# A change to a kernel

A Trainium2 kernel in raw Bass. Each change is traced through the code before it is run; then its result is given, and at the end why.

## The inputs

The reference program's inputs, by name, type and shape:

~~~text
x: float32 [32, 64, 256]
ctx_2048: float32 [32, 64, 256]
L0_attn_Wq: float32 [256, 256]
L0_attn_bq: float32 [256]
L0_attn_Wk: float32 [256, 256]
L0_attn_bk: float32 [256]
L0_attn_Wv: float32 [256, 256]
L0_attn_bv: float32 [256]
L0_xattn_W_q: float32 [64, 64]
L0_xattn_W_k: float32 [64, 64]
L0_xattn_W_v: float32 [64, 64]
L0_xattn_W_o: float32 [64, 64]
L0_ffn_gate_kernel: float32 [256, 8]
L0_ffn_w0_kernel: float32 [8, 256, 512]
L0_ffn_w1_kernel: float32 [8, 256, 512]
L0_ffn_wo_kernel: float32 [8, 512, 256]
~~~

## The kernel

This version passes the check below. Parts that the changes do not touch are left out, as marked.

~~~python
import concourse.bass as bass
from concourse import mybir
from contextlib import ExitStack
F32 = mybir.dt.float32
I32 = mybir.dt.int32
U32 = mybir.dt.uint32
F32R = mybir.dt.float32r
BF16 = mybir.dt.bfloat16
ALU = mybir.AluOpType
ACT = mybir.ActivationFunctionType
AX = mybir.AxisListType.X
NT = 16
D = 256
NE = 8
MLP = 512
CAP = 2048 + 128
NS = 39
RW = 260
SPLIT0, SPLIT, LAT = 20.0, 3.0, 0.15
PARTS = (("v", 0.6), ("p", 0.8), ("v", 0.4), ("t", 0.5), ("a", 0.5), ("t", 2.6), ("v", 1.1), ("p", 1.7), ("t", 1.05),
         ("v", 1.3), ("p", 1.2), ("a", 0.5), ("v", 0.6), ("t", 1.85), ("v", 0.6), ("t", 0.25), ("v", 0.3), ("v", 0.6),
         ("p", 0.8), ("v", 0.35), ("t", 1.3), ("a", 1.4), ("a", 1.4), ("t", 0.95), ("v", 1.3), ("a", 0.55), ("v", 0.6),
         ("t", 1.85), ("v", 0.5), ("p", 0.7), ("t", 0.9), ("v", 0.35), ("v", 0.6), ("p", 0.8), ("v", 0.35), ("t", 0.25),
         ("a", 0.3), ("t", 0.15), ("v", 0.1))
NEED = {2: ((2, 3),), 4: ((1, 5),), 6: ((2, 8), (2, 7), (3, 13)), 7: ((1, 8),), 9: ((1, 12),), 12: ((2, 13),),
        14: ((2, 14), (2, 15), (2, 16)), 19: ((4, 29),), 20: ((3, 23),), 21: ((1, 23),), 22: ((3, 27),),
        24: ((2, 24), (1, 26)), 26: ((2, 27),), 28: ((2, 28), (2, 30)), 36: ((1, 37),)}
GROUPS = ((0, 4), (4, 4), (8, 3), (11, 3), (14, 2))
NTOK = 2048
NEG4 = -4.0e9
EPS = 1e-5
C_ID, C_ROLL, C_UNROLL, C_LTRI, C_ONES = 0, 128, 256, 384, 512
C_MASK8, C_CAUSAL, C_REV, C_EBASE, C_LE, C_EIDX, C_PIDX, C_MHALF = 640, 648, 680, 688, 696, 760, 768, 769
CW = 770
W_QK, W_X, W_G, W_B = 0, 1024, 1536, 1552
WW = 1556
class Eng:
    def __init__(self, eng, sem):
        self.e, self.sem, self.n, self.seen = eng, sem, 0, {}
    def wait(self, *tags):
        for t in tags:
            if t is None:
                continue
            if isinstance(t, list):
                self.wait(*t)
                continue
            sem, val = t
            if self.seen.get(sem.name, 0) < val:
                self.e.wait_ge(sem, val)
                self.seen[sem.name] = val
    def done(self, ins):
        self.n += 1
        ins.then_inc(self.sem, 1)
        return (self.sem, self.n)
class Banks:
    def __init__(self, tensor):
        self.t, self.idle, self.last = tensor, list(range(8)), [None] * 8
    def take(self, eng):
        b = self.idle.pop(0)
        eng.wait(self.last[b])
        return b, self.t[:, b, :]
    def free(self, b, *tags):
        self.last[b] = list(tags)
        self.idle.append(b)
def bc(ap, axis, n):
    a = ap.unsqueeze(axis)
    shape = list(a.shape)
    shape[axis] = n
    return a.broadcast_to(shape)
def program(nc, x, ctx, wpack, cpack, ipack, bvrow, w0, w1, wo, out):
    es = ExitStack()
    with es:
        def sb(name, shape, dt=F32):
            return es.enter_context(nc.sbuf_tensor(name, shape, dt))
        def sem(name):
            return es.enter_context(nc.semaphore(name))
        XS = nc.dram_tensor("xs_scratch", (NE * CAP, RW), F32, kind="Internal").ap()
        WS_LO = nc.dram_tensor("lo_scratch", (3, 128, NE * 1024), BF16, kind="Internal").ap()
        PS = es.enter_context(nc.psum_tensor("ps", [128, 8, 512], F32))
        banks = Banks(PS)
        XF = sb("XF", [128, NT * D])
        X = XF[:, :].rearrange("p (i d) -> p i d", i=NT)
        CTX = sb("CTX", [128, 3, D])
        CP = sb("CP", [128, CW])
        IP = sb("IP", [128, 17], I32)
        WP = sb("WP", [128, WW])
        WH = [sb(n, [128, NE * 1024], F32R) for n in ("WH0", "WH1", "WHO")]
        FA = sb("FA", [128, 4096])
        FB = sb("FB", [128, 4096])
        WL = [t[:, :].bitcast(BF16) for t in (FA, FB, XF)]
        STG = sb("STG", [128, 3, 512])
        KBDF = FA[:, 0:2048]
        KBD = KBDF.rearrange("p (c h n) -> p c h n", c=2, h=8)
        QK = FA[:, 2048:3072].rearrange("p (r j n) -> p r j n", r=2, j=4)
        XT = FA[:, 3072:3584].rearrange("p (c n) -> p c n", c=4)
        WPV = FA[:, 3584:4096].rearrange("p (k m) -> p k m", k=2)
        S1 = FB[:, 0:512]
        BV = FB[:, 512:768]
        PT = FB[:, 1024:2048].rearrange("p (r n) -> p r n", r=2)
        VA = FB[:, 2048:2864].rearrange("p (r h d) -> p r h d", r=3, h=16)
        XN = FB[:, 2864:3376].rearrange("p (r d) -> p r d", r=2)
        OS = FB[:, 3376:3888].rearrange("p (r h d) -> p r h d", r=2, h=16)
        ST = sb("ST", [128, 6])
        MV = sb("MV", [128, NT, 3, 2])
        RS = sb("RS", [128, NT, 3, 2])
        M1 = sb("M1", [128, 2, 16])
        RD = sb("RD", [128, 2, 16])
        XN2F = sb("XN2F", [128, 4 * D])
        XN2 = XN2F[:, :].rearrange("p (r d) -> p r d", r=4)
        QT2 = sb("QT2", [128, 2, 128])
        KB2F = sb("KB2F", [128, 1024])
        KB2 = KB2F[:, :].rearrange("p (c h e) -> p c h e", c=4, h=4)
        VA2F = sb("VA2F", [128, 3 * 528])
        VA2 = VA2F[:, :].rearrange("p (r s h d) -> p r s h d", r=3, s=2, h=8)
        S2 = sb("S2", [128, 512])
        M2 = sb("M2", [128, 2, 8])
        PT2 = sb("PT2", [128, 2, 512])
        RD2 = sb("RD2", [128, 2, 8])
        AOF = sb("AOF", [128, 2 * D])
        AO = AOF[:, :].rearrange("p (r d) -> p r d", r=2)
        XA = sb("XA", [128, 8, RW])
        XT3 = sb("XT3", [128, 2, 128])
        L = sb("L", [128, NT, 8])
        G = sb("G", [128, 2, 11, 4, 8])
        G1 = sb("G1", [128, len(GROUPS), 6, 4])
        TE = sb("TE", [128, 48])
        WS = sb("WS", [128, 2, 4])
        ACC = sb("ACC", [128, NT + 1, 8])
        IDX = sb("IDX", [128, 2, NT], U32)
        TB = sb("TB", [128, 24, 8])
        TL = sb("TL", [128, 64])
        TI = sb("TI", [128, 4, 8], I32)
        TAB = sb("TAB", [128, 2], I32)
        PADROW = XA[:, 7, :]
        XG = VA2F[:, 0:6 * RW].rearrange("p (r n) -> p r n", r=6)
        XH = sb("XH", [128, 2, 128], F32R)
        XL = sb("XL", [128, 2, 128], F32R)
        GH = sb("GH", [128, 4, 128], F32R)
        GL = sb("GL", [128, 4, 128], F32R)
        XB = AOF[:, 0:128].bitcast(BF16).rearrange("p (k n) -> p k n", k=2)
        GB = AOF[:, 128:384].bitcast(BF16).rearrange("p (k n) -> p k n", k=4)
        SG = PT2
        GG = XN2F[:, :].rearrange("p (r n) -> p r n", r=2)
        Y = CTX
        def flat(ap):
            return ap.rearrange("p k n -> p (k n)")
        PE = Eng(nc.tensor, sem("s_pe"))
        AC = Eng(nc.scalar, sem("s_act"))
        DV = Eng(nc.vector, sem("s_dve"))
        PO = Eng(nc.gpsimd, sem("s_pool"))
        SP = Eng(nc.sync, sem("s_sp"))
        v, a, p, t_, s = nc.vector, nc.scalar, nc.gpsimd, nc.tensor, nc.sync
        T = {}
        def load(name, dst, src):
            q = sem("d_" + name)
            s.dma_start(dst, src).then_inc(q, 16)
            T[name] = (q, 16)
        def old(name, i):
            return T[name, i] if i is not None and i >= 0 else None
        def cp(c, n):
            return CP[:, c:c + n]
        ident, roll, unroll = cp(C_ID, 128), cp(C_ROLL, 128), cp(C_UNROLL, 128)
        xv = x.rearrange("(g j p) d -> g p j d", p=128, j=4)
        cv = ctx.rearrange("(i p) d -> i p d", p=128)
        load("x0", X[:, 0:4, :], xv[0])
        load("cp", CP[:, :], cpack)
        load("wp", WP[:, :], wpack[:, 0:WW])
        load("wv", FA[:, 3584:4096], wpack[:, WW:WW + 512])
        load("bv", BV[0:1, :], bvrow)
        for i in range(3):
            load(f"ctx{i}", CTX[:, i, :], cv[i])
        load("ip", IP[:, :], ipack)
        for g in range(1, 4):
            load(f"x{g}", X[:, 4 * g:4 * g + 4, :], xv[g])
        T["va1"] = PO.done(p.memset(VA[:, :, :, 16:17], 1.0))
        T["va2"] = PO.done(p.memset(VA2[:, :, :, :, 32:33], 1.0))
        T["kb2"] = PO.done(p.memset(KB2[:, :, :, :], 0.0))
        T["acc", -1] = PO.done(p.memset(ACC[:, 0, :], 0.0))
        T["xa0"] = PO.done(p.memset(XA[:, :, 256:RW], 0.0))
        T["pad0"] = PO.done(p.memset(PADROW[:, 0:256], 0.0))
        PO.wait(T["ip"], T["pad0"], T["xa0"])
        T["pad"] = PO.done(p.tensor_copy(PADROW[:, 259:260].bitcast(I32), IP[:, 16:17]))
        q_pad = sem("q_pad")
        q_out = [sem(f"q_out{i}") for i in range(NT)]
        AC.wait(T["pad"])
        a.dma_start(XS.rearrange("(e r) n -> r e n", e=NE)[0:128], bc(PADROW, 1, NE)).then_inc(q_pad, 16)
        a.dma_start(out[NTOK:NTOK + 128, :], PADROW[:, 0:D]).then_inc(q_pad, 16)
        T["padded"] = (q_pad, 32)
        PE.wait(T["cp"], T["bv"])
        b, bk = banks.take(PE)
        tag = PE.done(t_.matmul(bk[:, 0:D], CP[0:1, C_ONES:C_ONES + 128], BV[0:1, :], start=True, stop=True))
        DV.wait(tag)
        T["bvb"] = DV.done(v.tensor_copy(BV[:, :], bk[:, 0:D]))
        banks.free(b, T["bvb"])
        aggr = [None]
        def ln_stats(i, k, *deps):
            DV.wait(aggr[0], *deps)
            tag = DV.done(v.bn_stats(ST[:, :], X[:, i, :]))
            DV.wait(tag)
            aggr[0] = tag = DV.done(v.bn_aggr(MV[:, i, k, :], ST[:, :]))
            yield
            PO.wait(tag, T["cp"])
            tag = PO.done(p.tensor_scalar(RS[:, i, k, 0:1], MV[:, i, k, 1:2], EPS, None, ALU.add))
            PO.wait(tag)
            T["rs", i, k] = PO.done(p.tensor_tensor(RS[:, i, k, 1:2], RS[:, i, k, 0:1], cp(C_MHALF, 1), ALU.pow))
            yield
        def normed(dst, i, k, *deps):
            DV.wait(T["rs", i, k], *deps)
            return DV.done(v.tensor_scalar(dst, X[:, i, :], MV[:, i, k, 0:1], RS[:, i, k, 1:2],
                                           ALU.subtract, ALU.mult))
        def a0(i):
            yield from ln_stats(i, 0, T[f"x{i // 4}"])
        def a1(i):
            T["xn", i] = normed(XN[:, i % 2, :], i, 0, old("tr", i - 2))
            yield
        def a2(i):
            xn = XN[:, i % 2, :]
            b, bk = banks.take(PE)
            PE.wait(T["xn", i], T["cp"])
            for c, (k, m) in enumerate(((0, ident), (1, ident), (0, roll), (1, roll))):
                ins = t_.transpose(bk[:, c * 128:(c + 1) * 128], xn[:, k * 128:(k + 1) * 128], m)
            T["tr", i] = PE.done(ins)
            yield
            AC.wait(T["tr", i], old("qkv", i - 1))
            T["xt", i] = AC.done(a.copy(flat(XT), bk))
            banks.free(b, T["xt", i])
            yield
        def a3(i):
            xt, r = XT, i % 2
            PE.wait(T["xt", i], T["wp"], T["wv"])
            b, bk = banks.take(PE)
            for j in range(4):
                c = j % 2
                for k in range(2):
                    o = W_QK + k * 512 + (j // 2) * 256 + c * 128
                    ins = t_.matmul(bk[:, j * 128:(j + 1) * 128], WP[:, o:o + 128], xt[:, 2 * c + k, :],
                                    start=(k == 0), stop=(k == 1))
            qk = PE.done(ins)
            b2, bk2 = banks.take(PE)
            for c in range(2):
                for k in range(2):
                    ins = t_.matmul(bk2[:, c * 128:(c + 1) * 128], xt[:, 2 * c + k, :], WPV[:, k, c * 128:(c + 1) * 128],
                                    start=(k == 0), stop=(k == 1))
            T["qkv", i] = PE.done(ins)
            yield
            DV.wait(qk, T["wp"], old("s1", i - 2), old("kbd", i - 2))
            T["qk", i] = DV.done(v.tensor_tensor(QK[:, r, :, :], bk.rearrange("p (j n) -> p j n", j=4),
                                                 bc(WP[:, W_B:W_B + 4], 2, 128), ALU.add))
            banks.free(b, T["qk", i])
            DV.wait(T["qkv", i], T["bvb"], T["va1"], old("pv", i - 3))
            T["va", i] = DV.done(v.tensor_tensor(VA[:, i % 3, :, 0:16],
                                                 bk2[:, 0:D].rearrange("p (h d) -> p h d", h=16),
                                                 BV[:, :].rearrange("p (h d) -> p h d", h=16), ALU.add))
            banks.free(b2, T["va", i])
            yield
            PO.wait(T["qk", i], T["cp"], old("s1", i - 1))
            for c in range(2):
                T["kbd", i] = PO.done(p.tensor_tensor(KBD[:, c, :, :], bc(QK[:, r, 2 + c, :], 1, 8),
                                                      bc(cp(C_MASK8, 8), 2, 128), ALU.mult))
            yield
        def a4(i):
            r = i % 2
            b, bk = banks.take(PE)
            PE.wait(T["qk", i], T["kbd", i])
            for c in range(2):
                for w in range(4):
                    ins = t_.matmul(bk[32 * w:32 * w + 32, c * 256:(c + 1) * 256], QK[:, r, c, 32 * w:32 * w + 32],
                                    KBD[:, c, :, 32 * w:32 * w + 32], start=True, stop=True)
            T["s1", i] = PE.done(ins)
            yield
            s1 = S1.rearrange("p (h k) -> p h k", h=16)
            DV.wait(T["s1", i], old("pt", i - 1))
            tag = DV.done(v.tensor_tensor(s1, bk.rearrange("p (h k) -> p h k", h=16),
                                          bc(cp(C_CAUSAL, 32), 1, 16), ALU.add))
            banks.free(b, tag)
            DV.wait(tag, old("sub", i - 1))
            tag = DV.done(v.tensor_reduce(M1[:, r, :], s1, AX, ALU.max))
            yield
            PO.wait(tag)
            T["sub", i] = PO.done(p.tensor_tensor(s1, s1, bc(M1[:, r, :], 2, 32), ALU.subtract))
            yield
            AC.wait(T["sub", i])
            T["exp", i] = AC.done(a.activation(S1, S1, ACT.Exp, scale=0.25))
            yield
        def a5(i):
            DV.wait(T["exp", i], old("pv", i - 2))
            T["pt", i] = DV.done(v.transpose(PT[:, i % 2, :], S1))
            yield
        def a6(i):
            r = i % 2
            b, bk = banks.take(PE)
            PE.wait(T["pt", i], T["va", i])
            for h in range(16):
                for w in range(4):
# ... lines 295 to 299 left out
            o = bk[:, 0:272].rearrange("p (h d) -> p h d", h=16)
            DV.wait(T["pv", i], old("os", i - 2))
            tag = DV.done(v.reciprocal(RD[:, r, :], o[:, :, 16]))
            DV.wait(tag, old("perm", i - 2), old("x2a", i - 2))
# ... lines 304 to 306 left out
        def a7(i):
# ... lines 308 to 312 left out
            yield
            PO.wait(T["os", i], T["xn", i])
            T["x2a", i] = PO.done(p.tensor_tensor(X[:, i, 0:128], X[:, i, 0:128],
                                                  OS[:, r, 0:8, :].rearrange("p h d -> p (h d)"), ALU.add))
            DV.wait(T["perm", i], T["xn", i])
            tag = DV.done(v.tensor_tensor(X[:, i, 128:256], X[:, i, 128:256], bk[:, 0:128], ALU.add))
            banks.free(b, tag)
            yield
            yield from ln_stats(i, 1, tag, T["x2a", i])
        def a8(i):
            T["xn2", i] = normed(XN2[:, i % 4, :], i, 1, old("df", i - 4))
            yield
        def a9(i):
            r = i % 2
            xn2 = XN2[:, i % 4, :]
            PE.wait(T["xn2", i], T[f"ctx{i}"], T["wp"])
            b, bk = banks.take(PE)
            for c in range(2):
                t_.matmul(bk[:, 256 + c * 128:256 + (c + 1) * 128], CTX[:, i % 3, c * 128:(c + 1) * 128],
                          WP[:, W_X + 128:W_X + 256], start=True, stop=True)
            for c in range(2):
                ins = t_.matmul(bk[:, c * 128:(c + 1) * 128], xn2[:, c * 128:(c + 1) * 128],
                                WP[:, W_X:W_X + 128], start=True, stop=True)
            qk2 = PE.done(ins)
            b2, bk2 = banks.take(PE)
            v2 = PE.done(t_.matmul(bk2[:, 0:256], WP[:, W_X + 256:W_X + 384], CTX[:, i % 3, :],
                                   start=True, stop=True))
            T["qkv2", i] = v2
            yield
            AC.wait(qk2, T["kb2"], old("s2", i - 1))
            T["qt2", i] = AC.done(a.copy(QT2[:, :, :].rearrange("p c n -> p (c n)"), bk[:, 0:256]))
            for h in range(4):
                q = slice(32 * h, 32 * h + 32)
                T["kbd2", i] = AC.done(a.copy(KB2[q, :, h, :],
                                              bk[q, 256:512].rearrange("p (cb e) -> p cb e", cb=4)))
            banks.free(b, T["kbd2", i])
            yield
            AC.wait(v2, T["va2"], old("pv2", i - 3))
            AC.done(a.copy(VA2[:, i % 3, 0, :, 0:32], bk2[:, 0:256].rearrange("p (h d) -> p h d", h=8)))
            for w in range(4):
                o = 32 * (w ^ 1)
                T["vv2", i] = AC.done(a.copy(VA2[32 * w:32 * w + 32, i % 3, 1, :, 0:32],
                                             bk2[o:o + 32, 0:256].rearrange("p (h d) -> p h d", h=8)))
            banks.free(b2, T["vv2", i])
            yield
        def b0(i):
            r = i % 2
            b, bk = banks.take(PE)
            PE.wait(T["qt2", i], T["kbd2", i])
            for c in range(2):
                for bb in range(2):
                    ins = t_.matmul(bk[64 * bb:64 * bb + 64, c * 256:(c + 1) * 256],
                                    QT2[:, c, 64 * bb:64 * bb + 64],
                                    KB2[:, 2 * c + bb, :, :].rearrange("p h e -> p (h e)"), start=True, stop=True)
            T["s2", i] = PE.done(ins)
            yield
            sv = bk.rearrange("p (h e) -> p h e", h=8)
            DV.wait(T["s2", i], old("sub2", i - 2))
            tag = DV.done(v.tensor_reduce(M2[:, r, :], sv, AX, ALU.max))
            DV.wait(tag, old("pt2", i - 1))
            T["sub2", i] = DV.done(v.tensor_tensor(S2[:, :].rearrange("p (h e) -> p h e", h=8), sv,
                                                   bc(M2[:, r, :], 2, 64), ALU.subtract))
            banks.free(b, T["sub2", i])
            yield
            AC.wait(T["sub2", i])
            T["exp2", i] = AC.done(a.activation(S2[:, :], S2[:, :], ACT.Exp, scale=32.0 ** -0.5))
            yield
        def b1(i):
            DV.wait(T["exp2", i], old("pv2", i - 2))
            T["pt2", i] = DV.done(v.transpose(PT2[:, i % 2, :], S2[:, :]))
            yield
        def b2(i):
            r = i % 2
            b, bk = banks.take(PE)
            PE.wait(T["pt2", i], T["vv2", i])
            for h in range(8):
                for e2 in range(2):
                    for w in range(4):
                        q = slice(32 * w, 32 * w + 32)
                        ins = t_.matmul(bk[q, h * 33:(h + 1) * 33],
                                        PT2[q, r, h * 64 + e2 * 32:h * 64 + e2 * 32 + 32],
# ... lines 394 to 403 left out
            yield
            PO.wait(T["ao", i])
            T["df", i] = PO.done(p.tensor_tensor(AO[:, r, :], XN2[:, i % 4, :], AO[:, r, :], ALU.subtract))
            yield
# ... lines 408 to 421 left out
        def b4(i):
            T["xn3", i] = normed(XA[:, i % 8, 0:D], i, 2, old("scat", owner(i - 8)), T["xa0"],
                                     T["padded"] if i == 7 else None)
            yield
        def b5(i):
            b, bk = banks.take(PE)
            PE.wait(T["xn3", i])
            for k in range(2):
                ins = t_.transpose(bk[:, k * 128:(k + 1) * 128], XA[:, i % 8, k * 128:(k + 1) * 128], ident)
            tag = PE.done(ins)
            yield
            AC.wait(tag, old("lg", i - 1))
            T["xt3", i] = AC.done(a.copy(flat(XT3[:, :, :]), bk[:, 0:256]))
            banks.free(b, T["xt3", i])
            yield
        def b6(i):
            b, bk = banks.take(PE)
            PE.wait(T["xt3", i])
            for k in range(2):
                ins = t_.matmul(bk[:, 0:8], XT3[:, k, :], WP[:, W_G + 8 * k:W_G + 8 * k + 8],
                                start=(k == 0), stop=(k == 1))
            T["lg", i] = PE.done(ins)
            yield
            DV.wait(T["lg", i])
            T["l", i] = DV.done(v.tensor_copy(L[:, i, :], bk[:, 0:8]))
            banks.free(b, T["l", i])
            yield
        q_sc = [sem(f"q_sc{g}") for g in range(len(GROUPS))]
        def dv(ins_waits, make):
            DV.wait(*ins_waits)
            return DV.done(make())
        def owner(i):
            return next((g for g, (o, n) in enumerate(GROUPS) if o <= i < o + n), None)
        def chosen(lg, m, eq, c, r, sel, n, dep):
            yield "v", 0.1
            tag = dv([dep], lambda: v.tensor_reduce(m, lg, AX, ALU.max))
            yield "v", 0.1
            tag = dv([tag], lambda: v.tensor_tensor(eq, lg, bc(m, 2, 8), ALU.is_equal))
            yield "v", 0.1
            tag = dv([tag], lambda: v.tensor_tensor(c, eq, bc(cp(C_REV, 8), 1, n), ALU.mult))
            yield "v", 0.1
            tag = dv([tag], lambda: v.tensor_reduce(r, c, AX, ALU.max))
            yield "v", 0.1
            tag = dv([tag], lambda: v.tensor_tensor(sel, c, bc(r, 2, 8), ALU.is_equal))
            return tag
        def route(g):
# ... lines 468 to 476 left out
            r1 = xa[:, :, 258]
            PO.wait(T["ip"], T["xa0"], T["padded"], old("scat", owner(o - 8)))
            tok = PO.done(p.tensor_copy(xa[:, :, 259].bitcast(I32), IP[:, o:o + n]))
            DV.wait(T["xa0"], T["padded"], old("scat", owner(o - 8)))
# ... lines 481 to 515 left out
            yield "v", 0.1
            tag = dv([tag], lambda: v.tensor_reduce(pp, tts, AX, ALU.add))
            yield "v", 0.1
            idx = dv([tag], lambda: v.tensor_copy(IDX[:, :, o:o + n], pp))
            T["scat", g] = (q_sc[g], 32 * n)
            for j in range(n):
                for k in range(2):
                    yield "p", 1.05
                    PO.wait(tok, w2t, idx, T["xn3", o + n - 1])
                    p.indirect_dma_start(XS, bass.IndirectOffsetOnAxis(IDX[:, k, o + j:o + j + 1], 0),
                                         xa[:, j, :], None).then_inc(q_sc[g], 16)
        srcs = (w0.rearrange("e (k p) m -> e p k m", p=128), w1.rearrange("e (k p) m -> e p k m", p=128),
                wo.rearrange("e (j p) d -> e p j d", p=128))
        q_ld = [sem(f"q_ld{k}") for k in range(3)]
        q_lo = [sem(f"q_lo{k}") for k in range(3)]
        NP = 48
        def piece(n):
            w, c = (2, 0, 1)[n // 16], n % 16
            return w, c, slice(512 * c, 512 * c + 512), STG[:, n % 3, :]
        def split(n):
            if 0 <= n - 2 < NP:
                w, c, cols, st = piece(n - 2)
                lo = st.bitcast(BF16)[:, 0:512]
                DV.wait(T["wh", n - 2])
                tag = DV.done(v.tensor_tensor(lo, st, WH[w][:, cols].bitcast(F32), ALU.subtract))
                SP.wait(tag)
                s.dma_start(WS_LO[w, :, cols], lo).then_inc(q_lo[(n - 2) % 3], 16)
                T["lo", n - 2] = (q_lo[(n - 2) % 3], 16 * ((n - 2) // 3 + 1))
            if 0 <= n - 1 < NP:
                w, c, cols, st = piece(n - 1)
                AC.wait(T["ld", n - 1])
                T["wh", n - 1] = AC.done(a.copy(WH[w][:, cols], st))
            if n < NP:
                w, c, cols, st = piece(n)
                src = srcs[w][c // 2]
                h = c % 2
                SP.wait(old("lo", n - 3))
                if w < 2:
                    ins = s.dma_start(st, src[:, h, :])
                else:
                    ins = s.dma_start(st.rearrange("p (j d) -> p j d", j=2), src[:, 2 * h:2 * h + 2, :])
                ins.then_inc(q_ld[n % 3], 16)
                T["ld", n] = (q_ld[n % 3], 16 * (n // 3 + 1))
        stages = [a0, a1, a2, a3, a4, a5, a6, a7, a8, a9, b0, b1, b2, b3, b4, b5, b6]
        def tile(i):
            for stage in stages:
# ... lines 562 to 565 left out
                if stage is a7 and i == NT - 1:
                    SP.wait(*[T[n, i] for n in ("qkv", "s1", "pv", "os", "perm", "x2a")])
                    for w, t in ((0, FA), (1, FB)):
                        SP.wait(*[T["lo", n] for n in range(16 * w + 16, 16 * w + 32)])
                        load(f"wl{w}", t[:, :].bitcast(BF16), WS_LO[w])
                if stage is b4 and i % 4 == 3:
                    SP.wait(*[T["xn3", k] for k in range(i - 3, i + 1)], *[T["out", k] for k in range(i - 3, i + 1)],
                            *[T["lo", n] for n in range(i - 3, i + 1)])
                    cols = slice(512 * (i - 3), 512 * (i + 1))
                    load(f"wl2_{i}", WL[2][:, cols], WS_LO[2, :, cols])
        ways = {i: tile(i) for i in range(NT)}
        at = {i: (0, 9.0 + 3.0 * (i // 4)) for i in ways}
        ended, free = {}, dict.fromkeys("vpta", 0.0)
        n_split, t_split, routes, routed = 0, SPLIT0, {}, 0
        def ready(i):
            k, t = at[i]
            for d, q in NEED.get(k, ()):
                if i >= d:
                    if (i - d, q) not in ended:
                        return None
                    t = max(t, ended[i - d, q])
            if k == 34 and i >= 8 and ("scat", owner(i - 8)) not in T:
                return None
            if PARTS[k][0] == "t" and len(banks.idle) < (2 if k in (5, 20) else 1):
                return None
            return max(t, free[PARTS[k][0]])
        while ways or routes or n_split < NP + 2:
            can = [(t, i, "tile") for i in ways if (t := ready(i)) is not None]
            if n_split < NP + 2:
                can.append((max(t_split, free["v"]), -1, "split"))
            for g, (way, e, dur, t) in routes.items():
                if e != "t" or banks.idle:
                    can.append((max(t, free[e]), -2, ("route", g)))
            t, i, what = min(can, key=lambda c: c[:2])
            if what == "tile":
                k = at[i][0]
                e, dur = PARTS[k]
                next(ways[i])
                free[e] = t + dur
                ended[i, k] = t + dur + LAT
                at[i] = (k + 1, t + dur + LAT)
                if k + 1 == len(PARTS):
                    assert next(ways.pop(i), 0) == 0
                    while routed < len(GROUPS) and all(
                            (j, len(PARTS) - 1) in ended for j in range(sum(GROUPS[routed]))):
                        way = route(routed)
                        routes[routed] = (way, *next(way), t + dur + LAT)
                        routed += 1
            elif what == "split":
                split(n_split)
                n_split += 1
                free["v"] = t + 0.6
                free["a"] = max(free["a"], t) + 0.5
                t_split = t + SPLIT
            else:
                way, e, dur, _ = routes.pop(what[1])
                free[e] = t + dur
                nxt = next(way, None)
                if nxt:
                    routes[what[1]] = (way, *nxt, t + dur + LAT)
        b, bk = banks.take(PE)
        PE.wait(T["acc", NT - 1])
        tag = PE.done(t_.matmul(bk[:, 0:8], cp(C_ONES, 128), ACC[:, NT, :], start=True, stop=True))
        tb = [TB[:, k, :] for k in range(24)]
        n = tb[0]
# ... lines 631 to 633 left out
        c, cumi, cex, ge, oh, t3, t4 = tb[1:8]
        tag = dv([nt], lambda: v.tensor_scalar(nu, n, 127.0, None, ALU.add))
        tag = dv([tag], lambda: v.tensor_scalar(sh, nu, 7, None, ALU.logical_shift_right))
        tag = dv([tag], lambda: v.tensor_copy(c, sh))
        CL = TB[:, 16:24, :]
        tag = dv([tag], lambda: v.tensor_tensor(CL, bc(c, 1, 8), cp(C_LE, 64).rearrange("p (f e) -> p f e", f=8),
                                                ALU.mult))
        tag = dv([tag], lambda: v.tensor_reduce(cumi, CL, AX, ALU.add))
        tag = dv([tag], lambda: v.tensor_tensor(cex, cumi, c, ALU.subtract))
        pidx = cp(C_PIDX, 1)
# ... lines 644 to 659 left out
        b, bk = banks.take(PE)
# ... lines 661 to 667 left out
        SP.wait(T["tab"], T["padded"], *[T["scat", g] for g in range(len(GROUPS))])
        PE.wait(T["tab"], T["wh", NP - 1], *[T[n] for n in ("wl0", "wl1", "wl2_3", "wl2_7", "wl2_11", "wl2_15")])
        def f0(j):
            SP.wait(old("add", j - 6))
            row = s.value_load(TAB[j:j + 1, 1:2], min_val=0, max_val=NE * CAP - 128)
            s.dma_start(XG[:, j % 6, :], XS[bass.ds(row, 128), :]).then_inc(q_xg[j % 6], 16)
            T["xg", j] = (q_xg[j % 6], 16 * (j // 6 + 1))
# ... lines 675 to 721 left out
        def f4(j):
# ... lines 723 to 735 left out
            t3 = DV.done(v.tensor_tensor(ws[:, 2:3], ws[:, 0:1], ws[:, 1:2], ALU.add))
            AC.wait(T["y", j], t3, old("add", j - 3))
            T["yw", j] = tag = AC.done(a.mul(Y[:, j % 3, :], bk[:, 0:D], ws[:, 2:3]))
            banks.free(b, tag)
            PO.wait(tag, T["xg", j], T["padded"], *[T["out", i] for i in range(NT)], old("add", j - 1))
            p.indirect_dma_start(out, bass.IndirectOffsetOnAxis(XG[:, j % 6, 259:260].bitcast(U32), 0),
                                 Y[:, j % 3, :], None, compute_op=ALU.add).then_inc(q_add, 16)
            T["add", j] = (q_add, 16 * (j + 1))
        fst = [f0, None, f1_, f2, f3, f4]
        for it in range(NS + len(fst)):
            for k in reversed(range(len(fst))):
                if fst[k] is not None and 0 <= it - k < NS:
                    fst[k](it - k)
        s.wait_ge(q_add, 16 * NS)
        SP.wait(T["padded"], *[T["out", i] for i in range(NT)])
def constants():
    import numpy as np
    c = np.zeros((128, CW), np.float32)
    r = np.arange(128)
    nat = (r // 64) * 64 + (r % 64 + 16) % 64
    c[:, C_ID:C_ID + 128] = np.eye(128)
    c[nat, C_ROLL + r] = 1.0
    c[r, C_UNROLL + nat] = 1.0
    c[:, C_LTRI:C_LTRI + 128] = r[:, None] < r[None, :]
    c[:, C_ONES:C_ONES + 128] = 1.0
    c[:, C_MASK8:C_MASK8 + 8] = (r // 16)[:, None] == np.arange(8)
    c[:, C_CAUSAL:C_CAUSAL + 32] = np.where(np.arange(32)[None, :] > (r % 32)[:, None], NEG4, 0.0)
    c[:, C_REV:C_REV + 8] = 8 - np.arange(8)
    c[:, C_EBASE:C_EBASE + 8] = CAP * np.arange(8) + 128
    c[:, C_LE:C_LE + 64] = (np.arange(8)[None, :] <= np.arange(8)[:, None]).reshape(1, 64)
    c[:, C_EIDX:C_EIDX + 8] = np.arange(8)
    c[:, C_PIDX] = r
    c[:, C_MHALF] = -0.5
    ip = np.concatenate([np.arange(NTOK).reshape(16, 128).T, NTOK + r[:, None]], axis=1).astype(np.int32)
    return c, np.ascontiguousarray(ip)
def kernel(**inputs):
    import numpy as np
    import concourse.bacc as bacc
    from concourse import mybir as mb
    from concourse.bass_utils import run_bass_kernel_spmd as run
    f = {k: np.asarray(a) for k, a in inputs.items()}
    wp = np.zeros((128, WW + 512), np.float32)
    qk = np.concatenate([f["L0_attn_Wq"].T, f["L0_attn_Wk"].T], axis=1)
    wp[:, W_QK:W_QK + 1024] = qk.reshape(2, 128, 512).transpose(1, 0, 2).reshape(128, 1024)
    wp[:, WW:] = f["L0_attn_Wv"].T.reshape(2, 128, 256).transpose(1, 0, 2).reshape(128, 512)
    for k, w in enumerate((f["L0_xattn_W_" + n].T for n in "qkvo")):
        o = W_X + 128 * k
        wp[0:64, o:o + 64] = w
        wp[64:128, o + 64:o + 128] = w
    wp[:, W_G:W_G + 16] = f["L0_ffn_gate_kernel"].reshape(2, 128, 8).transpose(1, 0, 2).reshape(128, 16)
    for k, n in enumerate(("L0_attn_bq", "L0_attn_bk")):
        wp[:, W_B + 2 * k:W_B + 2 * k + 2] = f[n].reshape(2, 128).T
    cpk, ipk = constants()
    arrays = {
        "x": f["x"].reshape(NTOK, D), "ctx": f["ctx_2048"].reshape(NTOK, D), "wpack": wp, "cpack": cpk, "ipack": ipk,
        "bvrow": f["L0_attn_bv"].reshape(1, D), "w0": f["L0_ffn_w0_kernel"], "w1": f["L0_ffn_w1_kernel"],
        "wo": f["L0_ffn_wo_kernel"],
    }
    arrays = {"in_" + k: np.ascontiguousarray(a) for k, a in arrays.items()}
    nc = bacc.Bacc("TRN2", target_bir_lowering=False, num_devices=1)
    args = [nc.dram_tensor(k, a.shape, mb.dt.from_np(a.dtype), kind="ExternalInput").ap() for k, a in arrays.items()]
    o = nc.dram_tensor("out_0", (NTOK + 128, D), mb.dt.float32, kind="ExternalOutput").ap()
    program(nc, *args, o)
    r = run(nc, [arrays], core_ids=[0])
    return r.results[0]["out_0"][0:NTOK].reshape(32, 64, D)
~~~

## The check

Each version is built for the chip and then run in the instruction-level simulator with its race detector on. The run must end, and the outputs must be finite and agree with the reference within bounds. A version can fail by a data race, a semaphore race, a deadlock, NaN or inf, wrong values, a read of memory that it has not written, or a refusal by the build. The simulator fills memory that was never written with NaN and refuses most reads of bytes that still belong to an earlier tile. The race detector takes semaphore waits and drains, with what follows from them, as order. Queue order serves between TensorE's matmuls and transposes, except in the row-tile case below; on another engine it does not order a compute instruction's write after an earlier compute instruction's read, whatever the distance. It also counts as data races, when nothing orders them, two engines on one PSUM bank and 32-partition quadrant, reads included; two matmuls from different row tiles of one tiling mode into one bank and quadrant; and two Pool instructions in which different Q7 cores both read or both write the same 16 partitions, the cores being counted from each operand's start partition. A wait on an engine's compute instruction covers its earlier compute instructions. Most reads of SBUF or PSUM bytes last written under another tensor's name are refused, padding included.

## Change 1, to the kernel above

~~~diff
--- before.py
+++ after.py
@@ -16,24 +16,26 @@
 CAP = 2048 + 128
 NS = 39
 RW = 260
-SPLIT0, SPLIT, LAT = 20.0, 3.0, 0.15
-PARTS = (("v", 0.6), ("p", 0.8), ("v", 0.4), ("t", 0.5), ("a", 0.5), ("t", 2.6), ("v", 1.1), ("p", 1.7), ("t", 1.05),
-         ("v", 1.3), ("p", 1.2), ("a", 0.5), ("v", 0.6), ("t", 1.85), ("v", 0.6), ("t", 0.25), ("v", 0.3), ("v", 0.6),
-         ("p", 0.8), ("v", 0.35), ("t", 1.3), ("a", 1.4), ("a", 1.4), ("t", 0.95), ("v", 1.3), ("a", 0.55), ("v", 0.6),
-         ("t", 1.85), ("v", 0.5), ("p", 0.7), ("t", 0.9), ("v", 0.35), ("v", 0.6), ("p", 0.8), ("v", 0.35), ("t", 0.25),
+SPLIT0, SPLIT, LAT, POOL = 20.0, 2.5, 0.2, 2
+PARTS = (("v", 0.6), ("p", 0.8), ("v", 0.4), ("t", 0.5), ("a", 0.6), ("t", 2.6), ("a", 1.0), ("v", 0.75), ("t", 1.0),
+         ("v", 1.3), ("p", 1.0), ("a", 0.55), ("v", 0.6), ("t", 1.6), ("v", 0.6), ("t", 0.25), ("v", 0.25), ("v", 0.6),
+         ("p", 0.8), ("v", 0.35), ("t", 1.75), ("a", 0.55), ("a", 1.35), ("t", 0.9), ("v", 1.3), ("a", 0.55), ("v", 0.6),
+         ("t", 2.0), ("v", 0.6), ("p", 0.7), ("t", 0.5), ("v", 0.35), ("v", 0.6), ("p", 0.8), ("v", 0.35), ("t", 0.25),
          ("a", 0.3), ("t", 0.15), ("v", 0.1))
-NEED = {2: ((2, 3),), 4: ((1, 5),), 6: ((2, 8), (2, 7), (3, 13)), 7: ((1, 8),), 9: ((1, 12),), 12: ((2, 13),),
-        14: ((2, 14), (2, 15), (2, 16)), 19: ((4, 29),), 20: ((3, 23),), 21: ((1, 23),), 22: ((3, 27),),
-        24: ((2, 24), (1, 26)), 26: ((2, 27),), 28: ((2, 28), (2, 30)), 36: ((1, 37),)}
+ALSO = {16: ("p", 0.45)}
+SIDE = (6, 22)
+NEED = {2: ((2, 3),), 4: ((2, 5),), 6: ((2, 8),), 7: ((2, 8), (3, 13)), 8: ((0, 6),), 9: ((1, 12),), 12: ((2, 13),),
+        14: ((2, 14), (2, 15), (2, 16)), 19: ((4, 29),), 20: ((3, 23),), 21: ((2, 23),), 22: ((3, 27),),
+        24: ((2, 24), (1, 26)), 26: ((2, 27),), 27: ((0, 22),), 28: ((2, 28), (2, 30)), 36: ((1, 37),)}
 GROUPS = ((0, 4), (4, 4), (8, 3), (11, 3), (14, 2))
 NTOK = 2048
 NEG4 = -4.0e9
 EPS = 1e-5
 C_ID, C_ROLL, C_UNROLL, C_LTRI, C_ONES = 0, 128, 256, 384, 512
-C_MASK8, C_CAUSAL, C_REV, C_EBASE, C_LE, C_EIDX, C_PIDX, C_MHALF = 640, 648, 680, 688, 696, 760, 768, 769
-CW = 770
+C_MASK2, C_CAUSAL, C_REV, C_EBASE, C_LE, C_EIDX, C_PIDX, C_MHALF = 640, 642, 674, 682, 690, 754, 762, 763
+CW = 764
 W_QK, W_X, W_G, W_B = 0, 1024, 1536, 1552
-WW = 1556
+WW = 1558
 class Eng:
     def __init__(self, eng, sem):
         self.e, self.sem, self.n, self.seen = eng, sem, 0, {}
@@ -89,10 +91,9 @@
         FB = sb("FB", [128, 4096])
         WL = [t[:, :].bitcast(BF16) for t in (FA, FB, XF)]
         STG = sb("STG", [128, 3, 512])
-        KBDF = FA[:, 0:2048]
-        KBD = KBDF.rearrange("p (c h n) -> p c h n", c=2, h=8)
-        QK = FA[:, 2048:3072].rearrange("p (r j n) -> p r j n", r=2, j=4)
-        XT = FA[:, 3072:3584].rearrange("p (c n) -> p c n", c=4)
+        KP = FA[:, 0:1024].rearrange("p (r c h n) -> p r c h n", r=2, c=2, h=2)
+        QT = FA[:, 1024:1536].rearrange("p (r c n) -> p r c n", r=2, c=2)
+        XT = FA[:, 1536:2560].rearrange("p (r c n) -> p r c n", r=2, c=4)
         WPV = FA[:, 3584:4096].rearrange("p (k m) -> p k m", k=2)
         S1 = FB[:, 0:512]
         BV = FB[:, 512:768]
@@ -107,9 +108,7 @@
         RD = sb("RD", [128, 2, 16])
         XN2F = sb("XN2F", [128, 4 * D])
         XN2 = XN2F[:, :].rearrange("p (r d) -> p r d", r=4)
-        QT2 = sb("QT2", [128, 2, 128])
-        KB2F = sb("KB2F", [128, 1024])
-        KB2 = KB2F[:, :].rearrange("p (c h e) -> p c h e", c=4, h=4)
+        QK2 = sb("QK2", [128, 2, 2, 2, 128])
         VA2F = sb("VA2F", [128, 3 * 528])
         VA2 = VA2F[:, :].rearrange("p (r s h d) -> p r s h d", r=3, s=2, h=8)
         S2 = sb("S2", [128, 512])
@@ -174,7 +173,6 @@
             load(f"x{g}", X[:, 4 * g:4 * g + 4, :], xv[g])
         T["va1"] = PO.done(p.memset(VA[:, :, :, 16:17], 1.0))
         T["va2"] = PO.done(p.memset(VA2[:, :, :, :, 32:33], 1.0))
-        T["kb2"] = PO.done(p.memset(KB2[:, :, :, :], 0.0))
         T["acc", -1] = PO.done(p.memset(ACC[:, 0, :], 0.0))
         T["xa0"] = PO.done(p.memset(XA[:, :, 256:RW], 0.0))
         T["pad0"] = PO.done(p.memset(PADROW[:, 0:256], 0.0))
@@ -221,52 +219,57 @@
                 ins = t_.transpose(bk[:, c * 128:(c + 1) * 128], xn[:, k * 128:(k + 1) * 128], m)
             T["tr", i] = PE.done(ins)
             yield
-            AC.wait(T["tr", i], old("qkv", i - 1))
-            T["xt", i] = AC.done(a.copy(flat(XT), bk))
+            AC.wait(T["tr", i], old("qkv", i - 2))
+            T["xt", i] = AC.done(a.copy(flat(XT[:, i % 2, :, :]), bk))
             banks.free(b, T["xt", i])
             yield
         def a3(i):
-            xt, r = XT, i % 2
+            xt, r = XT[:, i % 2, :, :], i % 2
             PE.wait(T["xt", i], T["wp"], T["wv"])
             b, bk = banks.take(PE)
-            for j in range(4):
-                c = j % 2
+            b2, bk2 = banks.take(PE)
+            for j, at_ in ((2, bk[:, 0:128]), (3, bk[:, 128:256]), (0, bk2[:, 256:384]), (1, bk2[:, 384:512])):
                 for k in range(2):
-                    o = W_QK + k * 512 + (j // 2) * 256 + c * 128
-                    ins = t_.matmul(bk[:, j * 128:(j + 1) * 128], WP[:, o:o + 128], xt[:, 2 * c + k, :],
-                                    start=(k == 0), stop=(k == 1))
-            qk = PE.done(ins)
-            b2, bk2 = banks.take(PE)
+                    o = W_QK + k * 512 + j * 128
+                    ins = t_.matmul(at_, WP[:, o:o + 128], xt[:, 2 * (j % 2) + k, :], start=(k == 0), stop=(k == 1))
+                if j == 3:
+                    kk = PE.done(ins)
             for c in range(2):
                 for k in range(2):
                     ins = t_.matmul(bk2[:, c * 128:(c + 1) * 128], xt[:, 2 * c + k, :], WPV[:, k, c * 128:(c + 1) * 128],
                                     start=(k == 0), stop=(k == 1))
             T["qkv", i] = PE.done(ins)
             yield
-            DV.wait(qk, T["wp"], old("s1", i - 2), old("kbd", i - 2))
-            T["qk", i] = DV.done(v.tensor_tensor(QK[:, r, :, :], bk.rearrange("p (j n) -> p j n", j=4),
-                                                 bc(WP[:, W_B:W_B + 4], 2, 128), ALU.add))
-            banks.free(b, T["qk", i])
-            DV.wait(T["qkv", i], T["bvb"], T["va1"], old("pv", i - 3))
+            AC.wait(kk, T["wp"], T["cp"], old("s1", i - 2))
+            for c in range(2):
+                for h in range(2):
+                    o = W_B + 2 + 2 * c + h
+                    T["kp", i] = AC.done(a.activation(KP[:, r, c, h, :], bk[:, c * 128:(c + 1) * 128], ACT.Identity,
+                                                      bias=WP[:, o:o + 1], scale=cp(C_MASK2 + h, 1)))
+            banks.free(b, T["kp", i])
+            yield
+            DV.wait(T["qkv", i], T["wp"], old("s1", i - 2))
+            T["qt", i] = DV.done(v.tensor_tensor(QT[:, r, :, :], bk2[:, 256:512].rearrange("p (c n) -> p c n", c=2),
+                                                 bc(WP[:, W_B:W_B + 2], 2, 128), ALU.add))
+            DV.wait(T["bvb"], T["va1"], old("pv", i - 3))
             T["va", i] = DV.done(v.tensor_tensor(VA[:, i % 3, :, 0:16],
                                                  bk2[:, 0:D].rearrange("p (h d) -> p h d", h=16),
                                                  BV[:, :].rearrange("p (h d) -> p h d", h=16), ALU.add))
-            banks.free(b2, T["va", i])
-            yield
-            PO.wait(T["qk", i], T["cp"], old("s1", i - 1))
-            for c in range(2):
-                T["kbd", i] = PO.done(p.tensor_tensor(KBD[:, c, :, :], bc(QK[:, r, 2 + c, :], 1, 8),
-                                                      bc(cp(C_MASK8, 8), 2, 128), ALU.mult))
+            banks.free(b2, T["qt", i], T["va", i])
             yield
         def a4(i):
             r = i % 2
             b, bk = banks.take(PE)
-            PE.wait(T["qk", i], T["kbd", i])
-            for c in range(2):
-                for w in range(4):
-                    ins = t_.matmul(bk[32 * w:32 * w + 32, c * 256:(c + 1) * 256], QK[:, r, c, 32 * w:32 * w + 32],
-                                    KBD[:, c, :, 32 * w:32 * w + 32], start=True, stop=True)
-            T["s1", i] = PE.done(ins)
+            PE.wait(T["qt", i], T["kp", i])
+            for q in range(4):
+                for c in range(2):
+                    p_, o = slice(32 * q, 32 * q + 32), 256 * c + 64 * q
+                    for w in range(4):
+                        n_ = slice(32 * w, 32 * w + 32)
+                        ins = t_.matmul(bk[n_, o:o + 64], QT[p_, r, c, n_], KP[p_, r, c, :, n_], start=True, stop=True)
+                T["s1", i] = PE.done(ins)
+                if q < 3:
+                    PE.wait(T["s1", i])
             yield
             s1 = S1.rearrange("p (h k) -> p h k", h=16)
             DV.wait(T["s1", i], old("pt", i - 1))
@@ -339,13 +342,9 @@
                                    start=True, stop=True))
             T["qkv2", i] = v2
             yield
-            AC.wait(qk2, T["kb2"], old("s2", i - 1))
-            T["qt2", i] = AC.done(a.copy(QT2[:, :, :].rearrange("p c n -> p (c n)"), bk[:, 0:256]))
-            for h in range(4):
-                q = slice(32 * h, 32 * h + 32)
-                T["kbd2", i] = AC.done(a.copy(KB2[q, :, h, :],
-                                              bk[q, 256:512].rearrange("p (cb e) -> p cb e", cb=4)))
-            banks.free(b, T["kbd2", i])
+            AC.wait(qk2, old("s2", i - 2))
+            T["qk2", i] = AC.done(a.copy(QK2[:, r, :, :, :].rearrange("p j c n -> p (j c n)"), bk))
+            banks.free(b, T["qk2", i])
             yield
             AC.wait(v2, T["va2"], old("pv2", i - 3))
             AC.done(a.copy(VA2[:, i % 3, 0, :, 0:32], bk2[:, 0:256].rearrange("p (h d) -> p h d", h=8)))
@@ -358,13 +357,17 @@
         def b0(i):
             r = i % 2
             b, bk = banks.take(PE)
-            PE.wait(T["qt2", i], T["kbd2", i])
-            for c in range(2):
-                for bb in range(2):
-                    ins = t_.matmul(bk[64 * bb:64 * bb + 64, c * 256:(c + 1) * 256],
-                                    QT2[:, c, 64 * bb:64 * bb + 64],
-                                    KB2[:, 2 * c + bb, :, :].rearrange("p h e -> p (h e)"), start=True, stop=True)
-            T["s2", i] = PE.done(ins)
+            PE.wait(T["qk2", i])
+            for q in range(4):
+                for c in range(2):
+                    h, p_ = 4 * c + q, slice(32 * q, 32 * q + 32)
+                    for bb in range(2):
+                        n_ = slice(64 * bb, 64 * bb + 64)
+                        ins = t_.matmul(bk[n_, h * 64:(h + 1) * 64], QK2[p_, r, 0, c, n_], QK2[p_, r, 1, c, n_],
+                                        start=True, stop=True)
+                T["s2", i] = PE.done(ins)
+                if q < 3:
+                    PE.wait(T["s2", i])
             yield
             sv = bk.rearrange("p (h e) -> p h e", h=8)
             DV.wait(T["s2", i], old("sub2", i - 2))
@@ -536,8 +539,9 @@
             if 0 <= n - 2 < NP:
                 w, c, cols, st = piece(n - 2)
                 lo = st.bitcast(BF16)[:, 0:512]
-                DV.wait(T["wh", n - 2])
-                tag = DV.done(v.tensor_tensor(lo, st, WH[w][:, cols].bitcast(F32), ALU.subtract))
+                E, en = (PO, p) if n % POOL == 0 else (DV, v)
+                E.wait(T["wh", n - 2])
+                tag = E.done(en.tensor_tensor(lo, st, WH[w][:, cols].bitcast(F32), ALU.subtract))
                 SP.wait(tag)
                 s.dma_start(WS_LO[w, :, cols], lo).then_inc(q_lo[(n - 2) % 3], 16)
                 T["lo", n - 2] = (q_lo[(n - 2) % 3], 16 * ((n - 2) // 3 + 1))
@@ -592,7 +596,7 @@
         while ways or routes or n_split < NP + 2:
             can = [(t, i, "tile") for i in ways if (t := ready(i)) is not None]
             if n_split < NP + 2:
-                can.append((max(t_split, free["v"]), -1, "split"))
+                can.append((max(t_split, free["p" if n_split % POOL == 0 else "v"]), -1, "split"))
             for g, (way, e, dur, t) in routes.items():
                 if e != "t" or banks.idle:
                     can.append((max(t, free[e]), -2, ("route", g)))
@@ -603,7 +607,10 @@
                 next(ways[i])
                 free[e] = t + dur
                 ended[i, k] = t + dur + LAT
-                at[i] = (k + 1, t + dur + LAT)
+                at[i] = (k + 1, t if k in SIDE else t + dur + LAT)
+                if k in ALSO:
+                    e, dur = ALSO[k]
+                    free[e] = max(free[e], t) + dur
                 if k + 1 == len(PARTS):
                     assert next(ways.pop(i), 0) == 0
                     while routed < len(GROUPS) and all(
@@ -613,9 +620,10 @@
                         routed += 1
             elif what == "split":
                 split(n_split)
+                e, dur = ("p", 1.2) if n_split % POOL == 0 else ("v", 0.6)
+                free[e] = max(free[e], t) + dur
+                free["a"] = max(free["a"], t) + 0.5
                 n_split += 1
-                free["v"] = t + 0.6
-                free["a"] = max(free["a"], t) + 0.5
                 t_split = t + SPLIT
             else:
                 way, e, dur, _ = routes.pop(what[1])
@@ -758,7 +766,7 @@
     c[r, C_UNROLL + nat] = 1.0
     c[:, C_LTRI:C_LTRI + 128] = r[:, None] < r[None, :]
     c[:, C_ONES:C_ONES + 128] = 1.0
-    c[:, C_MASK8:C_MASK8 + 8] = (r // 16)[:, None] == np.arange(8)
+    c[:, C_MASK2:C_MASK2 + 2] = (r // 16 % 2)[:, None] == np.arange(2)
     c[:, C_CAUSAL:C_CAUSAL + 32] = np.where(np.arange(32)[None, :] > (r % 32)[:, None], NEG4, 0.0)
     c[:, C_REV:C_REV + 8] = 8 - np.arange(8)
     c[:, C_EBASE:C_EBASE + 8] = CAP * np.arange(8) + 128
@@ -783,8 +791,12 @@
         wp[0:64, o:o + 64] = w
         wp[64:128, o + 64:o + 128] = w
     wp[:, W_G:W_G + 16] = f["L0_ffn_gate_kernel"].reshape(2, 128, 8).transpose(1, 0, 2).reshape(128, 16)
-    for k, n in enumerate(("L0_attn_bq", "L0_attn_bk")):
-        wp[:, W_B + 2 * k:W_B + 2 * k + 2] = f[n].reshape(2, 128).T
+    wp[:, W_B:W_B + 2] = f["L0_attn_bq"].reshape(2, 128).T
+    half = np.arange(128) // 16 % 2
+    for c in range(2):
+        for h in range(2):
+            rows = np.nonzero(half == h)[0]
+            wp[rows, W_B + 2 + 2 * c + h] = f["L0_attn_bk"][128 * c + rows]
     cpk, ipk = constants()
     arrays = {
         "x": f["x"].reshape(NTOK, D), "ctx": f["ctx_2048"].reshape(NTOK, D), "wpack": wp, "cpack": cpk, "ipack": ipk,
~~~

### Trace

1. Hunks in order.
- PARTS, NEED, ALSO, SIDE, POOL: build-time order of emission; parts 6 and 7 swap engines; NEED 4, 6, 7, 8, 21, 27 change.
- C_MASK8 becomes C_MASK2, later columns move down 6, CW 764, WW 1558.
- FA views: KP 0:1024, QT 1024:1536, XT 1536:2560 (two slots); KBD and QK go.
- QT2 and KB2F go; QK2 [128,2,2,2,128] comes; the "kb2" memset goes.
- a2: XT slot i%2, wait on qkv i-2.
- a3: K into bank b, Q and V into bank b2; ScalarE writes KP, VectorE writes QT and VA.
- a4: K=32 matmuls over four row tiles, a PE wait between them.
- a9, b0: one copy into QK2; K=32, M=64 matmuls over four row tiles.
- split: GpSimd does the subtract for even n.
- Scheduler loop: SIDE, ALSO, split timing.
- Host: MASK2 and four masked K-bias columns.

2. Tags at build time. `old(name, i)` raises if the tag is not yet emitted. Part 4 wants qkv i-2 (part 5): NEED (2,5). Part 6 wants s1 i-2 (part 8): (2,8). Part 7 wants s1 i-2 and pv i-3 (part 13): (2,8),(3,13). Part 21 wants s2 i-2 (part 23): (2,23). Each tile's generator runs its parts in sequence, so "kp" and "qt" exist at part 8. a3 and a9 still yield three times, so PARTS keeps 39 entries. a3 takes two banks and `ready` asks for 2 at k=5. Every tag is present.

3. Space and shapes. SBUF: QT2 and KB2F (1024+4096 bytes) go, QK2 (4096) comes, CP shrinks 24, WP grows 8: a net fall. The bias column is at most W_B+2+2+1 = 1557 < 1558. The `wv` load follows WW on both sides. C_MASK2 640:642, CAUSAL 642:674, REV 674:682, EBASE 682:690, LE 690:754, EIDX 754:762, 762, 763: no overlap.

4. XT slots. i=0 writes slot 0, i=1 slot 1, i=2 slot 0 after `old("qkv", 0)`, i=15 slot 1 after qkv 13. T["qkv", i] is the last a3 matmul, so it covers every XT read. The PE reads after T["xt", i]. KP, QT and XT are all views of FA, under one name.

5. Accumulation groups in a3. Bank b: j=2 k=0,1 then j=3 k=0,1. Bank b2: j=0, j=1, then V c=0, c=1. Does a later start=True spoil an open group? The Trainium skill, page "PSUM — Partial Sum Buffer", says first_mm clears bits, not data; each group ends before the next starts, so the sums stand. `o = k*512 + j*128` equals the old offset: j=3 gave 256+128 = 384.

6. Bank users in a3. ScalarE reads b after `kk`, which follows j=3; later PE writes go to b2. VectorE reads b2 only after T["qkv", i]. b is freed with the last "kp" tag, b2 with "qt" and "va"; `take` waits on those lists. No two engines meet on a bank. Only written columns are read: b 0:256, b2 0:512.

7. KP and QT reuse. Slot r is overwritten after `old("s1", i - 2)` on both engines; T["s1", i] ends as the q=3 tag, covering all a4 reads. The removed GpSimd block carried waits on qk, cp and s1 i-1 for KBD alone; "cp" is now in `AC.wait`. The four activations write disjoint KP parts, all 1024 columns across both slots. Identity with pointer scale and bias in SBUF fp32, PSUM input, is legal for ScalarE. The `wl0` load over FA waits on qkv and s1 of tile 15; s1 follows kp and qt, and a wait on an engine's compute instruction covers its earlier compute instructions.

8. a4 row tiles. Rows 32q are the row tile, all into bank b and all four quadrants. Do row tiles collide? `if q < 3: PE.wait(T["s1", i])` waits for the last matmul of q before q+1; the PE count rises each time, so `seen` does not skip it. Inside one q the row tile is fixed and w picks column tiles. q=3 starts at partition 96, a position the Trainium skill, page "TensorE: Matmul & The Clock Gate", lists as valid; lhsT and rhs share `p_`. Neighbouring matmuls in the same mode go to other banks, and a retaken bank passes through the freeing tag.

9. a4 values. Features 32q..32q+31 of chunk c hold heads 8c+2q and 8c+2q+1. KP[h] is k·mask + masked bias, with mask (r//16%2 == h); the host leaves bias zero on the other rows. Output column 256c+64q+32h+key equals 32·(8c+2q+h)+key, the old layout. q=0,c=0 fills 0:64; q=3,c=1 fills 448:512. All 512 columns of all partitions are written.

10. a9 and b0. `bk` holds Q in 0:256 and K in 256:512, so j=0 is Q and j=1 is K; `r` is defined in a9. The copy waits qk2 and s2 i-2, the last reader of slot r; b0 waits "qk2". Old: head h sat on rows 32h, column c·256+h·64. New: h=4c+q on rows 32q, columns (4c+q)·64, keys n_ = block bb, matching old cb=2c+bb. q=3,c=1 gives 448:512. Row tiles are separated by the same PE wait; M=64 outputs start at 0 and 64. The "kb2" wait on GpSimd goes; "va2" is still waited on before VA2 is written.

11. split on GpSimd. Operands `lo`, `st`, WH are SBUF, all starting at partition 0 over 128 partitions, so each Q7 core keeps its own 16. Writer order: `E.wait(T["wh", n - 2])` follows the ScalarE copy, which follows "ld". SP waits the tag before the store, and the reload waits `old("lo", n - 3)`: n=2 handles piece 0 in slot 0, reloaded at n=3 after (q_lo[0], 16); piece 47 is odd n=49 on VectorE. `lo` overlaps `st`: output element i lands at byte 2i, input i at byte 4i, so writes trail reads in an ascending stream. The Trainium skill does not say how GpSimd treats overlapping operands or a bf16 output; this is a residual risk of refusal, not a shown fault.

12. New emission order. Every engine's waits name tags already emitted, so no cycle arises among queues. Could the Python scheduler stall on banks? Bank holders free at v or a parts whose NEED points to older tiles, which may need a bank; the guard form is unchanged, though timings move. Single buffers S1, S2, XT3 keep NEED 9, 24, 36. SIDE and ALSO alter estimates only. route, tile and f1_ are partly left out and not judged.

13. Weighing. No certain fault was found. The riskiest new access is the row-tiled writes into one bank in a4 and b0, closed by `PE.wait(T["s1", i])` and `PE.wait(T["s2", i])`. Remaining possibilities, in order: a build refusal (GpSimd subtract, tile positions, scheduler stall), then a race exposed by the new order in omitted lines. The forecast is a pass.

Verdict before the run: it passes the check (chance of passing: 66 in 100).

### Result

The version passed the check.

## Why change 1 passed

A near version failed with a data race:

~~~text
PsumBankConflict: PSUM bank conflict (core 0): PE WRITE(ps) and the earlier PE WRITE(ps) both use PSUM bank 7, partitions 0-31, and nothing orders them: the earlier instruction is PE instruction #34 and engine PE is only synchronized with PE instructions through #21. PSUM collision: two Tensor Engine matmuls from different row tiles (stationary operands at SBUF partitions 0 and 32, tiling mode 32x32) write the same PSUM bank quadrant (partitions 0-31 and 0-31) without ordering. The PE array runs different row tiles of one tiling mode concurrently; on trn2 this is NRT error 1004 (PSUM_COLLISION) at 4 or more fp32 columns per matmul and silently wrong sums at 1-2 columns.
[cut]
~~~

From that version to this one:

~~~diff
--- before.py
+++ after.py
@@ -262,11 +262,13 @@
             b, bk = banks.take(PE)
             PE.wait(T["qt", i], T["kp", i])
-            for c in range(2):
-                for q in range(4):
+            for q in range(4):
+                for c in range(2):
                     p_, o = slice(32 * q, 32 * q + 32), 256 * c + 64 * q
                     for w in range(4):
                         n_ = slice(32 * w, 32 * w + 32)
                         ins = t_.matmul(bk[n_, o:o + 64], QT[p_, r, c, n_], KP[p_, r, c, :, n_], start=True, stop=True)
-            T["s1", i] = PE.done(ins)
+                T["s1", i] = PE.done(ins)
+                if q < 3:
+                    PE.wait(T["s1", i])
             yield
             s1 = S1.rearrange("p (h k) -> p h k", h=16)
@@ -357,11 +359,14 @@
             b, bk = banks.take(PE)
             PE.wait(T["qk2", i])
-            for h in range(8):
-                c, p_ = h // 4, slice(32 * (h % 4), 32 * (h % 4) + 32)
-                for bb in range(2):
-                    n_ = slice(64 * bb, 64 * bb + 64)
-                    ins = t_.matmul(bk[n_, h * 64:(h + 1) * 64], QK2[p_, r, 0, c, n_], QK2[p_, r, 1, c, n_],
-                                    start=True, stop=True)
-            T["s2", i] = PE.done(ins)
+            for q in range(4):
+                for c in range(2):
+                    h, p_ = 4 * c + q, slice(32 * q, 32 * q + 32)
+                    for bb in range(2):
+                        n_ = slice(64 * bb, 64 * bb + 64)
+                        ins = t_.matmul(bk[n_, h * 64:(h + 1) * 64], QK2[p_, r, 0, c, n_], QK2[p_, r, 1, c, n_],
+                                        start=True, stop=True)
+                T["s2", i] = PE.done(ins)
+                if q < 3:
+                    PE.wait(T["s2", i])
             yield
             sv = bk.rearrange("p (h e) -> p h e", h=8)
~~~

The most exposed place is the new K=32 score matmuls in `a4` and `b0`. `p_ = slice(32 * q, 32 * q + 32)` picks the row tile, and all four row tiles write the single bank `bk` over the same quadrants.

The rule comes from the Trainium skill, page "PSUM — Partial Sum Buffer", and the message agrees: different row tiles of one tiling mode may not write one bank and quadrant unordered, and queue order does not separate them.

The near version put one `PE.done(ins)` after its loops. Row tile 32 therefore followed row tile 0 with no wait. That matches the message: operands at partitions 0 and 32, bank 7, partitions 0-31. Tiling mode 32x32 fits `a4`, where `n_` is 32 wide. The pair is likely q=0, w=0 and q=1, w=0 at c=0. `b0` had the same gap, but no run shows it (not run).

The passing version makes `q` the outer loop, tags the last matmul of each row tile, and adds `if q < 3: PE.wait(T["s1", i])`, with `T["s2", i]` in `b0`. Each `done` raises the count, so `seen` never skips the wait. Inside one `q` only columns and column tiles change. The kernel before the change needed no such wait, since its score matmuls contracted over all 128 partitions. The pass settles nothing about the chip.

The trace in hindsight. Step 8 decided it: it named the four row tiles sharing one bank and closed the risk with `PE.wait(T["s1", i])`; step 10 did the same for `b0`. Two statements do not stand, and neither changed the result. Step 1 says parts 6 and 7 swap engines; they go from VectorE and GpSimd to ScalarE and VectorE. Step 12 says every wait names a tag already emitted, but `route` sets `T["scat", g] = (q_sc[g], 32 * n)` before it emits the scatter DMAs. `ready` asks only that this tag be in `T`, so `b4` can wait on DMAs not yet emitted. The run, not that argument, shows that no deadlock arose. The result settles, for the build and the simulator, the doubts of step 11 (bf16 output overlapping its input on GpSimd), step 12 (scheduler stall) and step 13 (tile positions, races from the new order). The chip's handling of the overlapping GpSimd subtract is not run. Step 12 rested partly on left-out lines of `route`, `tile` and `f1_`. Step 8's remark that neighbouring same-mode matmuls use other banks rested partly on the left-out operands of `a6` and `b2`.

To carry over. When a change splits a matmul's contraction into 32-partition slices that write one PSUM bank and quadrant in one tiling mode, check that TensorE waits on a completion tag of the earlier row tile, or has an explicit drain, before each new row tile writes the same quadrant.
